# A change to a kernel

A Trainium2 kernel in Tile for eight cores. Each change is traced through the code before it is run; then its result is given, and at the end why.

## The inputs

From the reference program:

~~~python
kernel_name = 'mk_perceiver_d1_seqx_r2_0a805f'
~~~

The reference program's inputs, by name, type and shape, before any split over the cores:

~~~text
x: bfloat16 [64, 32, 512]
ctx_768: bfloat16 [64, 257, 384]
L0_xattn_w_q: bfloat16 [512, 1024]
L0_xattn_w_k: bfloat16 [384, 1024]
L0_xattn_w_v: bfloat16 [384, 1024]
L0_xattn_w_o: bfloat16 [1024, 512]
L0_xattn_b_o: bfloat16 [512]
L0_attn_w_attn: bfloat16 [512, 1536]
L0_attn_w_proj: bfloat16 [512, 512]
L0_attn_decay_raw: bfloat16 [16]
L0_ffn_w1: bfloat16 [512, 2048]
L0_ffn_b1: bfloat16 [2048]
L0_ffn_w2: bfloat16 [2048, 512]
L0_ffn_b2: bfloat16 [512]
~~~

## The kernel

This version passes the check below.

~~~python
import numpy as np
import concourse.tile as tile
from concourse import mybir
from concourse.masks import make_identity
F32 = mybir.dt.float32
BF16 = mybir.dt.bfloat16
FP16 = mybir.dt.float16
I32 = mybir.dt.int32
I16 = mybir.dt.int16
ACT = mybir.ActivationFunctionType
OP = mybir.AluOpType
AX = mybir.AxisListType
E = mybir.EngineType
NB = 8
T = 32
C = 512
DC = 384
KV = 257
H = 16
GROUP = [list(range(8))]
RND = 49152.0
def input_shard_spec():
    eight = ("core_a", "core_b", "hbm")
    return {"x": (eight, None, None), "ctx_768": (eight, None, None)}
def kernel(tc, ins, outs):
    nc = tc.nc
    pe, dve, act, pool, sp = nc.tensor, nc.vector, nc.scalar, nc.gpsimd, nc.sync
    out = outs[0]
    x_d = ins["x"][:, :, :].flatten_outer_dims().rearrange("(n p) c -> p n c", p=128)
    ctx_d = ins["ctx_768"]
    def w_view(name, p=128):
        return ins[name][:, :].rearrange("(k p) n -> p k n", p=p)
    dist = np.maximum(np.arange(T)[:, None] - np.arange(T)[None, :], 0)
    l1p_np = np.tile(np.log1p(dist.astype(np.float32)), (4, 1)).astype(np.float32)
    caus_np = np.tile(np.where(np.arange(T)[None, :] > np.arange(T)[:, None], -1e30, 0.0), (4, 1)).astype(np.float32)
    l1p_d = nc.inline_tensor(l1p_np, name="l1p_tab")
    caus_d = nc.inline_tensor(caus_np, name="caus_tab")
    with (
        tc.tile_pool(name="w", bufs=1) as wp,
        tc.tile_pool(name="a", bufs=1) as ap,
        tc.tile_pool(name="wk", bufs=2) as wk,
        tc.psum_pool(name="ps", bufs=1) as ps,
    ):
        def psS(tag="S"):
            return ps.tile([128, 2, 512], F32, name="psS", tag=tag, bufs=2 if tag == "S" else 1)
        def psT(tag="u"):
            return ps.tile([128, 1024], BF16, name="psT", tag=tag)
        def psM(tag="u"):
            return ps.tile([128, 512], F32, name="psM", tag=tag)
        xb = ap.tile([128, 2, C], BF16, name="xb")
        sp.dma_start(out=xb[:, 0, :], in_=x_d[:, 0, :])
        act.dma_start(out=xb[:, 1, :], in_=x_d[:, 1, :])
        ctxa = ap.tile([128, NB, 2, DC], BF16, name="ctxa", tag="ctxa")
        ctx = [ctxa[:, b, :, :] for b in range(NB)]
        def load_ctx(b):
            sp.dma_start(out=ctx[b], in_=ctx_d[b, 0:256, :].rearrange("(k p) d -> p k d", p=128))
        wqk = [wp.tile([128, 7, 256], BF16, name=f"wqk{r}", tag=f"w1_{r}") for r in range(4)]
        wq = [t[:, 0:4, :] for t in wqk]
        wkk = [t[:, 4:7, :] for t in wqk]
        def load_qk(r):
            sp.dma_start(out=wkk[r], in_=w_view("L0_xattn_w_k")[:, :, r * 256:(r + 1) * 256])
            sp.dma_start(out=wq[r], in_=w_view("L0_xattn_w_q")[:, :, r * 256:(r + 1) * 256])
        ctxl = ap.tile([8, DC], BF16, name="ctxl")
        dr = wp.tile([128, H], BF16, name="dr")
        l1p = wp.tile([128, T], F32, name="l1p")
        caus = wp.tile([128, T], F32, name="caus")
        ctxlb = wp.tile([128, NB, DC], BF16, name="ctxlb", tag="w2")
        load_qk(0)
        act.dma_start(out=ctxl[:], in_=ctx_d[:, 256, :])
        load_ctx(0)
        act.dma_start(out=dr[:], in_=ins["L0_attn_decay_raw"][:].partition_broadcast(128))
        load_ctx(1)
        act.dma_start(out=l1p[:], in_=l1p_d[:, :])
        act.dma_start(out=caus[:], in_=caus_d[:, :])
        load_ctx(2)
        load_ctx(3)
        sp.dma_start(out=ctxlb[:], in_=ctx_d[:, 256, :].partition_broadcast(128))
        load_qk(1)
        load_qk(2)
        load_qk(3)
        wv = wp.tile([128, 3, 1024], BF16, name="wv")
        sp.dma_start(out=wv[:], in_=w_view("L0_xattn_w_v"))
        for b in range(4, NB):
            load_ctx(b)
        bo_b = wp.tile([128, C], BF16, name="bo_b")
        sp.dma_start(out=bo_b[:], in_=ins["L0_xattn_b_o"][:].partition_broadcast(128))
        wo = wp.tile([128, 8, C], BF16, name="wo", tag="wo")
        sp.dma_start(out=wo[:], in_=w_view("L0_xattn_w_o"))
        wa = wp.tile([128, 4, 3 * C], BF16, name="wa", tag="wa")
        sp.dma_start(out=wa[:], in_=w_view("L0_attn_w_attn"))
        wpj = wp.tile([128, 4, C], BF16, name="wpj")
        sp.dma_start(out=wpj[:], in_=w_view("L0_attn_w_proj"))
        ident = wp.tile([128, 128], BF16, name="ident")
        make_identity(nc, ident[:])
        nhalf = wp.tile([128, 2], F32, name="nhalf")
        pool.memset(nhalf[:], -0.5)
        ones = wp.tile([128, 128], BF16, name="ones")
        dve.memset(ones[:], 1.0)
        b2r = wp.tile([128, C], BF16, name="b2r")
        pool.memset(b2r[:], 0.0)
        for g in range(2):
            pw = psM("tu"[g])
            for i in range(22):
                pe.matmul(pw[:, 0:128], ones[:], ones[:], start=True, stop=True)
        def layernorm(src, dstT, col, tag="u", split=False):
            st = wk.tile([128, 6], F32, name="ln_st")
            dve.bn_stats(st[:], src)
            mv = wk.tile([128, 2], F32, name="ln_mv")
            dve.bn_aggr(mv[:], st[:])
            ve = wk.tile([128, 1], F32, name="ln_ve")
            dve.tensor_scalar(ve[:], mv[:, 1:2], 1e-5, None, op0=OP.add)
            rs = wk.tile([128, 1], F32, name="ln_rs")
            pool.tensor_tensor(rs[:], ve[:], nhalf[:, 0:1], op=OP.pow)
            if split:
                yield
            xn = wk.tile([128, C], BF16, name="ln_xn")
            dve.tensor_scalar(xn[:], src, mv[:, 0:1], rs[:, 0:1], op0=OP.subtract, op1=OP.mult)
            yield
            pt = psT(tag)
            for k in range(4):
                pe.transpose(pt[:, k * 128:(k + 1) * 128], xn[:, k * 128:(k + 1) * 128], ident[:])
            (dve.tensor_copy if split else act.copy)(dstT[:, :, col:col + 128], pt[:, 0:512].rearrange("p (k t) -> p k t", k=4))
            yield
        def layernorm2(src, dstT):
            mv = wk.tile([128, 2, 2], F32, name="ln2_mv", bufs=1)
            ve = wk.tile([128, 2], F32, name="ln2_ve", bufs=1)
            rs = wk.tile([128, 2], F32, name="ln2_rs", bufs=1)
            for n in range(2):
                st = wk.tile([128, 6], F32, name="ln_st")
                dve.bn_stats(st[:], src[:, n, :])
                dve.bn_aggr(mv[:, n, :], st[:])
            dve.tensor_scalar(ve[:], mv[:, :, 1], 1e-5, None, op0=OP.add)
            pool.tensor_tensor(rs[:], ve[:], nhalf[:], op=OP.pow)
            for n in range(2):
                xn = wk.tile([128, C], BF16, name="ln_xn")
                dve.tensor_scalar(xn[:], src[:, n, :], mv[:, n, 0:1], rs[:, n:n + 1], op0=OP.subtract, op1=OP.mult)
                pt = psT("tu"[n])
                for k in range(4):
                    pe.transpose(pt[:, k * 128:(k + 1) * 128], xn[:, k * 128:(k + 1) * 128], ident[:])
                dve.tensor_copy(dstT[:, :, n * 128:(n + 1) * 128], pt[:, 0:512].rearrange("p (k t) -> p k t", k=4))
        def run(gen):
            for _ in gen:
                pass
        xnT = ap.tile([128, 4, 256], BF16, name="xnT")
        ctxTa = ap.tile([128, NB, 3, KV], BF16, name="ctxTa", tag="ctxTa")
        ctxT = [ctxTa[:, b, :, :] for b in range(NB)]
        ctxlT = ap.tile([128, 3, NB], BF16, name="ctxlT")
        def prep_last():
            pt = psT()
            for d in range(3):
                pe.transpose(pt[:, d * 8:(d + 1) * 8], ctxl[:, d * 128:(d + 1) * 128], ident[0:8, 0:8])
            dve.tensor_copy(ctxlT[:], pt[:, 0:24].rearrange("p (d b) -> p d b", d=3))
        def prep_ctx(b, tag="t"):
            pt = psT(tag)
            for d in range(3):
                for k in range(2):
                    pe.transpose(pt[:, d * 256 + k * 128:d * 256 + (k + 1) * 128], ctx[b][:, k, d * 128:(d + 1) * 128], ident[:])
            cp = act.copy if b % 2 else dve.tensor_copy
            cp(ctxT[b][:, :, 0:256], pt[:, 0:768].rearrange("p (d k) -> p d k", d=3))
            pool.tensor_copy(ctxT[b][:, :, 256:257], ctxlT[:, :, b:b + 1])
        def sub_ctx(b):
            eng = dve if b < 2 else pool
            eng.tensor_tensor(ctx[b], ctx[b], ctxlb[:, b:b + 1, :].to_broadcast([128, 2, DC]), op=OP.subtract)
        qkT = [ap.tile([128, 3, NB, 128], BF16, name=f"qkT{r}", tag=f"qkT{r}") for r in range(4)]
        pcT = [[ap.tile([128, 3, 4, 128], BF16, name=f"pcT{n}_{r}", tag=f"pcT{n}_{r}") for r in range(4)] for n in range(2)]
        wkTs = {}
        def make_wkT(r):
            wkT = wkTs[r] = wk.tile([128, 2, DC], BF16, name="wkT")
            pt = psT("u")
            for m in range(2):
                for d in range(3):
                    o = m * DC + d * 128
                    pe.transpose(pt[:, o:o + 128], wkk[r][:, d, m * 128:(m + 1) * 128], ident[:])
            dve.tensor_copy(wkT[:], pt[:, 0:768].rearrange("p (m d) -> p m d", m=2))
        def make_qk(r):
            wkT = wkTs[r]
            qT = wk.tile([128, 2, 256], BF16, name="qT")
            pm = psM("t")
            for m in range(2):
                for k in range(4):
                    pe.matmul(pm[:, m * 256:(m + 1) * 256], wq[r][:, k, m * 128:(m + 1) * 128], xnT[:, k, :],
                              start=(k == 0), stop=(k == 3))
            for m in range(2):
                if r == 0 and m == 1:
                    dve.tensor_scalar(qT[:, m, :], pm[:, m * 256:(m + 1) * 256], 0.125, None, op0=OP.mult)
                elif r == 0:
                    act.mul(qT[:, m, :], pm[:, m * 256:(m + 1) * 256], 0.125)
            if r:
                act.mul(qT[:], pm[:].rearrange("p (m t) -> p m t", m=2), 0.125)
            for d in range(3):
                S = psS()
                for m in range(2):
                    for par in range(2):
                        p = slice(64 * par, 64 * par + 64)
                        pe.matmul(S[:, par, m * 256:(m + 1) * 256], wkT[p, m, d * 128:(d + 1) * 128], qT[p, m, :],
                                  start=True, stop=True)
                cp = dve.tensor_copy if d == 1 else act.copy
                cp(qkT[r][:, d, :, :].rearrange("p b (j t) -> p j b t", j=4),
                   S[:].rearrange("p a (m b t) -> p (a m) b t", m=2, b=NB))
        units = [(b0, r) for r in range(4) for b0 in (0, 2)] + [(b0, r) for r in range(4) for b0 in (4, 6)]
        live = {}
        def stage_a(u):
            b0, r = units[u]
            S = psS()
            for i in range(2):
                for d in range(3):
                    pe.matmul(S[:, i, 0:KV], qkT[r][:, d, b0 + i, :], ctxT[b0 + i][:, d, :], start=(d == 0), stop=(d == 2))
            nmx = wk.tile([128, 2], F32, name="nmx", bufs=4)
            dve.tensor_reduce(nmx[:], S[:, :, 0:KV], axis=AX.X, op=OP.max, negate=True)
            P = wk.tile([128, 2, KV + 3], BF16, name="P", bufs=4)
            sm = wk.tile([128, 2], F32, name="sm", bufs=4)
            rsm = wk.tile([128, 2], F32, name="rsm", bufs=4)
            for i in range(2):
                act.activation(P[:, i, 0:KV], S[:, i, 0:KV], ACT.Exp, bias=nmx[:, i:i + 1], accum_out=sm[:, i:i + 1])
            dve.reciprocal(rsm[:], sm[:])
            for i in range(2):
                (dve, pool)[i].tensor_scalar(P[:, i, 0:256], P[:, i, 0:256], rsm[:, i:i + 1], None, op0=OP.mult)
            live[u] = P
        def stage_c(u):
            P = live[u]
            pt = psT("t")
            PT = wk.tile([128, 4, 128], BF16, name="PT", bufs=3)
            for i in range(2):
                for k in range(2):
                    o = (i * 2 + k) * 128
                    pe.transpose(pt[:, o:o + 128], P[:, i, k * 128:(k + 1) * 128], ident[:])
            cp = dve.tensor_copy if u < 12 else act.copy
            cp(PT[:], pt[:, 0:512].rearrange("p (k r) -> p k r", k=4))
            live[u] = PT
        def stage_d(u):
            b0, r = units[u]
            PT = live.pop(u)
            O = psS("O")
            for i in range(2):
                for d in range(3):
                    for k in range(2):
                        pe.matmul(O[:, i, d * 128:(d + 1) * 128], ctx[b0 + i][:, k, d * 128:(d + 1) * 128], PT[:, i * 2 + k, :],
                                  start=(k == 0), stop=(k == 1))
            act.copy(pcT[b0 // 4][r][:, :, b0 % 4:b0 % 4 + 2, :].rearrange("p d b r -> p b d r"),
                     O[:, :, 0:DC].rearrange("p b (d r) -> p b d r", d=3))
        vl = ap.tile([128, 8, NB], F32, name="vl")
        def make_vl():
            pm = psM()
            for i in range(8):
                for d in range(3):
                    pe.matmul(pm[:, i * 8:(i + 1) * 8], wv[:, d, i * 128:(i + 1) * 128], ctxlT[:, d, :], start=(d == 0), stop=(d == 2))
            dve.tensor_copy(vl[:], pm[:, 0:64].rearrange("p (i b) -> p i b", i=8))
        oT = [ap.tile([128, 8, 128], BF16, name=f"oT{n}") for n in range(2)]
        x1 = [ap.tile([128, C], F32, name=f"x1_{n}") for n in range(2)]
        PARTS = ((0, 4), (4, 6), (6, 8))
        def xproj(n, g, pm=None):
            if g == 0:
                pool.tensor_tensor(x1[n][:], xb[:, n, :], bo_b[:], op=OP.add)
            h0, h1 = PARTS[g]
            w = h1 - h0
            pm = psM("u") if pm is None else pm
            for i in range(w):
                hp = h0 + i
                r, m = hp // 2, hp % 2
                for d in range(3):
                    for par in range(2):
                        h = hp * 2 + par
                        o = (par * 2 + m) * T
                        pe.matmul(pm[par * 64:par * 64 + 64, i * 128:(i + 1) * 128], wv[:, d, h * 64:(h + 1) * 64],
                                  pcT[n][r][:, d, :, o:o + T], start=(d == 0), stop=(d == 2))
            dve.tensor_tensor(oT[n][:, h0:h1, :].rearrange("p i (b t) -> p i b t", b=4),
                              pm[:, 0:w * 128].rearrange("p (i b t) -> p i b t", i=w, b=4),
                              vl[:, h0:h1, n * 4:(n + 1) * 4].unsqueeze(3).to_broadcast([128, w, 4, T]), op=OP.add)
        def wo_first(n, pm=None):
            pm = psM("u") if pm is None else pm
            for i in range(4):
                pe.matmul(pm[:], oT[n][:, i, :], wo[:, i, :], start=(i == 0), stop=False)
            return pm
        def wo_last(n, pm):
            for i in range(4, 8):
                pe.matmul(pm[:], oT[n][:, i, :], wo[:, i, :], start=False, stop=(i == 7))
            dve.tensor_tensor(x1[n][:], pm[:], x1[n][:], op=OP.add)
        def late_proj(n, pm):
            xproj(n, 2, psM("t")[:, 0:256])
            yield
            wo_last(n, pm)
            yield
        mask = ap.tile([128, 4, 4, T], F32, name="mask")
        def make_mask():
            ab = ap.tile([128, H], F32, name="dk_ab")
            act.activation(ab[:], dr[:], ACT.Abs)
            ex = ap.tile([128, H], F32, name="dk_ex")
            act.activation(ex[:], ab[:], ACT.Exp, scale=-1.0)
            lg = ap.tile([128, H], F32, name="dk_lg")
            act.activation(lg[:], ex[:], ACT.Ln, bias=1.0)
            mx = ap.tile([128, H], F32, name="dk_mx")
            pool.tensor_scalar(mx[:], dr[:], 0.0, None, op0=OP.max)
            dec = ap.tile([128, H], F32, name="dk_dec")
            pool.tensor_tensor(dec[:], mx[:], lg[:], op=OP.add)
            dperm = dec[:].rearrange("p (q s) -> p s q", s=4)
            for s in range(4):
                pool.tensor_tensor(mask[:, s, :, :], dperm[:, s, :].unsqueeze(2).to_broadcast([128, 4, T]),
                                   l1p[:].unsqueeze(1).to_broadcast([128, 4, T]), op=OP.mult)
            act.activation(mask[:], mask[:], ACT.Ln, bias=1.0)
            for s in range(4):
                pool.tensor_tensor(mask[:, s, :, :], caus[:].unsqueeze(1).to_broadcast([128, 4, T]), mask[:, s, :, :], op=OP.subtract)
        x2 = x1
        SC = float(1.0 / np.sqrt(np.float32(32.0)))
        mhl = ap.tile([128, 2, 4 * 4 * T], BF16, name="mhl")
        def split_mask():
            flat = mask[:].rearrange("p s h k -> p (s h k)")
            pool.tensor_copy(mhl[:, 0, :], flat)
            pool.tensor_tensor(mhl[:, 1, :], flat, mhl[:, 0, :], op=OP.subtract)
        def selfattn(n, fine):
            xT = wk.tile([128, 4, 128], BF16, name="saxT")
            yield from layernorm(x1[n][:], xT, 0, split=fine)
            qk = wk.tile([128, 8, 128], BF16, name="saqk")
            for g in range(2):
                pm = psS("OS"[g])[:, 0, :] if fine else psM() if g == 0 else psS()[:, 0, :]
                for i in range(4):
                    for k in range(4):
                        c0 = (g * 4 + i) * 128
                        pe.matmul(pm[:, i * 128:(i + 1) * 128], wa[:, k, c0:c0 + 128], xT[:, k, :], start=(k == 0), stop=(k == 3))
                if g == 0:
                    dve.tensor_scalar(qk[:, 0:4, :], pm[:, 0:512].rearrange("p (i t) -> p i t", i=4), SC, None, op0=OP.mult)
                elif fine:
                    act.copy(qk[:, 4:6, :], pm[:, 0:256].rearrange("p (i t) -> p i t", i=2))
                    dve.tensor_copy(qk[:, 6:8, :], pm[:, 256:512].rearrange("p (i t) -> p i t", i=2))
                else:
                    act.copy(qk[:, 4:8, :], pm[:, 0:512].rearrange("p (i t) -> p i t", i=4))
                yield
            if fine:
                warm = wk.tile([128, 1], F32, name="sawarm", bufs=1)
                act.activation(warm[:], nhalf[:, 0:1], ACT.Exp)
            sc = wk.tile([128, 4, 4, T], F32, name="sasc")
            pT = wk.tile([128, H * T], BF16, name="sapT")
            hs = [sc[:, s2 * 2:s2 * 2 + 2, :, :].rearrange("p s h k -> p (s h) k") for s2 in range(2)]
            mx = [wk.tile([128, 2, 4], F32, name="samx") for _ in hs]
            ssum = [wk.tile([128, H // 2], F32, name="sasum") for _ in hs]
            rsum = [wk.tile([128, H // 2], F32, name="sarsum") for _ in hs]
            pb = [wk.tile([128, H * T // 2], BF16, name="sapb") for _ in hs]
            def wide8(t):
                return t[:].unsqueeze(2).to_broadcast([128, H // 2, T])
            def value():
                pm = psM()
                for k in range(4):
                    pe.matmul(pm[:, 0:512], xT[:, k, :], wa[:, k, 1024:1536], start=(k == 0), stop=(k == 3))
                V = wk.tile([128, C], BF16, name="saV")
                return pm, V
            if fine:
                pm, V = value()
            Ss = []
            def top(i):
                dve.tensor_reduce(mx[i][:], Ss[i][:, :, 0:128].rearrange("p s (h k) -> p s h k", h=4), axis=AX.X, op=OP.max)
            def less(i):
                dve.tensor_tensor(sc[:, i * 2:i * 2 + 2, :, :], Ss[i][:, :, 0:128].rearrange("p s (h k) -> p s h k", h=4),
                                  mx[i][:].unsqueeze(3).to_broadcast([128, 2, 4, T]), op=OP.subtract)
                act.activation(hs[i], hs[i], ACT.Exp)
            for s2 in range(2):
                S = psS("OS"[s2] if fine else "S")
                Ss.append(S)
                for ss in range(2):
                    for j in range(2):
                        o = (s2 * 2 + ss) * 128
                        pe.matmul(S[:, ss, 0:128], ident[:], mhl[:, j, o:o + 128], start=(j == 0), stop=False)
                if fine and s2 == 0:
                    continue
                for i in ((0, 1) if fine else (s2,)):
                    for hq in range(4):
                        for b in range(4):
                            for ss in range(2):
                                s = i * 2 + ss
                                r = slice(32 * s, 32 * s + 32)
                                cb = slice(32 * b, 32 * b + 32)
                                pe.matmul(Ss[i][cb, ss, hq * 32:(hq + 1) * 32], qk[r, hq, cb], qk[r, 4 + hq, cb], start=False, stop=(hq == 3),
                                          tile_position=(32 * s, 32 * b))
                if not fine:
                    top(s2)
                    less(s2)
                yield
            if fine:
                for i in range(2):
                    top(i)
                for i in range(2):
                    less(i)
            else:
                pm, V = value()
            act.copy(V[:], pm[:, 0:512])
            yield
            for i in range(2):
                dve.tensor_reduce(ssum[i][:], hs[i], axis=AX.X, op=OP.add)
            for i in range(2):
                dve.reciprocal(rsum[i][:], ssum[i][:])
            for i in range(2):
                dve.tensor_tensor(pb[i][:].rearrange("p (h k) -> p h k", h=H // 2), hs[i], wide8(rsum[i]), op=OP.mult)
            for i in range(2):
                dve.transpose(pT[:, i * 256:(i + 1) * 256], pb[i][:])
            yield
            yT = wk.tile([128, 4, 128], BF16, name="sayT")
            for b2 in range(2):
                Y = psS("OS"[b2] if fine else "S")
                for hq in range(4):
                    for s in range(4):
                        for bb in range(2):
                            b = b2 * 2 + bb
                            r = slice(32 * b, 32 * b + 32)
                            h = 4 * hq + s
                            j = 4 * s + hq
                            pe.matmul(Y[32 * s:32 * s + 32, bb, hq * 32:(hq + 1) * 32], V[r, h * 32:(h + 1) * 32],
                                      pT[r, j * 32:(j + 1) * 32], start=True, stop=True, tile_position=(32 * b, 32 * s))
                cp = dve.tensor_copy if fine and b2 else act.copy
                cp(yT[:, :, b2 * 64:(b2 + 1) * 64].rearrange("p h (b q) -> p b h q", b=2),
                   Y[:, :, 0:128].rearrange("p b (h q) -> p b h q", h=4))
                yield
            pm = psM()
            for k in range(4):
                pe.matmul(pm[:], yT[:, k, :], wpj[:, k, :], start=(k == 0), stop=(k == 3))
            dve.tensor_tensor(x2[n][:], pm[:], x1[n][:], op=OP.add)
            yield
        yo = [[ap.tile([128, 256], BF16, name=f"yo{n}_{c}") for c in range(2)] for n in range(2)]
        def ffn(n, sizes, tags, script):
            xT = wk.tile([128, 4, 128], BF16, name="ffxT")
            yield from layernorm(x2[n][:], xT, 0, "tu"[n], split=(n == 1))
            yT = ap.tile([128, 16, 128], BF16, name=f"ffyT{n}", tag=f"qkT{n + 1}")
            po = psM("tu"[n])
            st = {}
            ng = len(sizes)
            starts = [sum(sizes[:g]) for g in range(ng)]
            def up(g):
                w = sizes[g] * 128
                S = psS(tags[g % len(tags)])
                for i in range(sizes[g]):
                    f = starts[g] + i
                    o = S[:, 0, i * 128:(i + 1) * 128]
                    for k in range(4):
                        pe.matmul(o, w1[k][:, f * 128:(f + 1) * 128], xT[:, k, :], start=(k == 0), stop=False)
                    pe.matmul(o, b1r[:, f * 128:(f + 1) * 128], ones[:], start=False, stop=True)
                st[g] = S
            def fixed(g):
                w = sizes[g] * 128
                nn = nbuf[n][:, g % (4 - n), 0:w]
                act.mul(nn, st[g][:, 0, 0:w], 256.0)
                st[g] = [nn]
            def knot(g):
                w = sizes[g] * 128
                nn = st[g][0]
                fb = ap.tile([128, 3, 512], FP16, name="ffn_b", tag=f"pcT{n}_{g % 4}")
                ff, g0, g1 = fb[:, 0, :].bitcast(I16), fb[:, 1, :], fb[:, 2, :]
                kk = kbuf[:, g % 2, 0:w]
                dve.tensor_scalar(kk, nn, -64, None, op0=OP.bitwise_and)
                st[g] = [ff[:, 0:w], g0[:, 0:w], g1[:, 0:w], kk, nn]
            def frac(g):
                ff, g0, g1, kk, nn = st[g]
                dve.tensor_scalar(ff, nn.bitcast(I16)[:, 0::2], 63, None, op0=OP.bitwise_and)
            def gelu(g):
                ff, g0, g1, kk, nn = st[g]
                act.activation(g0, kk, ACT.Gelu, scale=1.0 / 256)
                act.activation(g1, kk, ACT.Gelu, scale=1.0 / 256, bias=0.25)
            slow = (0, 1, 2) if n == 0 else (1, 2)
            def diff(g):
                ff, g0, g1, kk, nn = st[g]
                (pool if g in slow else dve).tensor_tensor(g1, g1, g0, op=OP.subtract)
            def edge(g):
                ff, g0, g1, kk, nn = st[g]
                (pool if g in slow else dve).tensor_tensor(g1, ff, g1, op=OP.mult)
            def total(g):
                ff, g0, g1, kk, nn = st[g]
                dve.scalar_tensor_tensor(g0, g1, 1.0 / 64, g0, op0=OP.mult, op1=OP.add)
            def rnd(g):
                ff, g0, g1, kk, nn = st.pop(g)
                dve.tensor_scalar(yT[:, starts[g]:starts[g] + sizes[g], :].rearrange("p a t -> p (a t)"), g0, RND, RND, op0=OP.add, op1=OP.subtract)
            def down(g):
                if g == 0:
                    pe.matmul(po[:], ones[:], b2r[:], start=True, stop=False)
                for f in range(starts[g], starts[g] + sizes[g]):
                    pe.matmul(po[:], yT[:, f, :], w2[:, f, :], start=False, stop=(g == last and f == starts[g] + sizes[g] - 1))
            last = [int(t[1]) for t in script.split() if t[0] == "d"][-1]
            fns = {"u": up, "M": fixed, "K": knot, "F": frac, "g": gelu, "d": down, "D": diff, "E": edge, "S": total, "R": rnd}
            for token in script.split():
                fns[token[0]](int(token[1]))
                yield
            q = wk.tile([128, C], F32, name="ffq", bufs=1)
            for h in range(2):
                c = slice(h * 256, h * 256 + 256)
                act.activation(q[:, c], po[:, c], ACT.Copy, bias=RND)
                dve.scalar_tensor_tensor(yo[n][h][:], q[:, c], RND, x2[n][:, c], op0=OP.subtract, op1=OP.add)
            yield
        out_v = out[:, :, :].rearrange("(r h b) t c -> h (b t) r c", r=8, h=2)
        def gather(n):
            parts = [every[n][:, h, :, :] for h in range(2)]
            with tc.collective(replica_groups=GROUP, shared_outs=parts, sems=2) as cc:
                incs = [cc.remote_dma_broadcast_einops(parts[h], yo[n][h][:], remote_sem=cc.sems[h], repeat="R p f -> S p R f")
                        for h in range(2)]
                for h in range(2):
                    cc.wait_inc(cc.sems[h], incs[h], acquire=[parts[h]])
            for h in range(2):
                (sp, act)[h if n else 0].dma_start(out=out_v[n][:, :, h * 256:(h + 1) * 256], in_=parts[h])
        make_wkT(0)
        layernorm2(xb, xnT)
        make_mask()
        make_qk(0)
        prep_last()
        prep_ctx(0, "t")
        prep_ctx(1, "u")
        x0 = None
        def chain(*gens):
            for g in gens:
                yield from g
        def step(gen, k=1, ahead=0):
            for _ in range(k):
                if ahead:
                    with tc.high_priority(offset=ahead):
                        end = next(gen, 1) is not None
                else:
                    end = next(gen, 1) is not None
                if end:
                    return False
            return True
        NU = len(units)
        for s in range(NU + 3):
            if s < NU:
                stage_a(s)
            if s == 0:
                prep_ctx(2, "t")
                prep_ctx(3, "u")
            if s % 2 == 0 and s // 2 + 1 < 4:
                make_wkT(s // 2 + 1)
                make_qk(s // 2 + 1)
            if 1 <= s < 5:
                sub_ctx(s - 1)
            if 3 <= s < 7:
                prep_ctx(s + 1, "u")
            if 7 <= s < 11:
                sub_ctx(s - 3)
            if s == 5:
                make_vl()
                split_mask()
            if s == 9:
                w1 = [wp.tile([128, 2048], BF16, name=f"w1_{k}", tag=f"w1_{k}") for k in range(4)]
                for k in range(4):
                    sp.dma_start(out=w1[k][:], in_=ins["L0_ffn_w1"][k * 128:(k + 1) * 128, :])
            if s == 12:
                w2 = wp.tile([128, 16, C], BF16, name="w2", tag="w2")
                sp.dma_start(out=w2[:], in_=w_view("L0_ffn_w2"))
                b1r = ap.tile([128, 2048], BF16, name="b1r", tag="qkT0")
                pool.memset(b1r[:], 0.0)
                sp.dma_start(out=b1r[0:1, :], in_=ins["L0_ffn_b1"][:].unsqueeze(0))
                sp.dma_start(out=b2r[0:1, :], in_=ins["L0_ffn_b2"][:].unsqueeze(0))
            if s == 11:
                x0 = chain(late_proj(0, wo0), selfattn(0, False))
            if x0 is not None:
                step(x0, {11: 2, 12: 2, 13: 0, 14: 2, 15: 4, 16: 3, 17: 0, 18: 0}[s], 300)
            if 0 <= s - 2 < NU:
                stage_c(s - 2)
            if 0 <= s - 3 < NU:
                stage_d(s - 3)
            if s == 8:
                xproj(0, 0)
            if s == 9:
                xproj(0, 1)
            if s == 10:
                wo0 = wo_first(0)
            if s == 15:
                xproj(1, 0)
            if s == 16:
                run(x0)
                nbuf = [ap.tile([128, 4 - n, 512], I32, name=f"nbuf{n}", tag=("ctxTa", "qkT3")[n]) for n in range(2)]
                kbuf = wp.tile([128, 2, 512], I32, name="kbuf")
                f0 = ffn(0, (4, 4, 4, 4), ("S",), "u0 M0 u1 M1 K0 g0 F0 K1 g1 F1 D0 E0 D1 E1 u2 M2 u3 K2 M3 S0 R0 g2 S1 D2 d0 R1 K3 g3 d1 F2 E2 F3 D3 E3 S3 R3 d3 S2 R2 d2")
                late = psS("S")
                wo1 = wo_first(1, late[:, 1, :])
                xproj(1, 1, late[:, 0, 0:256])
            if s == 17:
                step(f0, 2)
                hot = wk.tile([128, 1], F32, name="gelu_hot", bufs=1)
                tc.keep_in_program_order(act.activation(hot[:], nhalf[:, 0:1], ACT.Gelu))
        every = [wp.tile([128, 2, 8, 256], BF16, name="every0", tag="wa"), ap.tile([128, 2, 8, 256], BF16, name="every1", tag="ctxa")]
        def last_proj():
            xproj(1, 2, late[:, 0, 256:512])
            yield
            wo_last(1, wo1)
            yield
        x1g = chain(last_proj(), selfattn(1, True))
        f1 = ffn(1, (2, 4, 4, 4, 2), ("S", "S", "O"), "u0 M0 u1 K0 g0 M1 F0 u2 K1 g1 F1 D1 E1 D0 M2 E0 u3 K2 S0 F2 g2 R0 M3 u4 D2 E2 K3 g3 F3 M4 d0 K4 S1 g4 R1 F4 D3 d1 E3 S2 R2 S3 D4 d2 E4 R3 S4 d3 R4 d4")
        def warm_clock(k):
            pm = psS("O")
            for i in range(k):
                pe.matmul(pm[:, 0, :], ones[:], wo[:, 0, :], start=True, stop=True)
        def script(text):
            for token in text.split():
                if token == "h":
                    act.activation(hot[:], nhalf[:, 0:1], ACT.Gelu)
                elif token[0] == "w":
                    warm_clock(int(token[1:]))
                else:
                    step({"x": x1g, "f": f0, "g": f1}[token[0]], 1, 0 if token[0] == "f" else 600)
        with tc.manual_schedule(engines={E.DVE, E.Activation, E.Pool, E.PE}):
            script("x:a1 x:a2 f:u0 f:M0 x:b1 f:u1 f:M1 x:b2 w1 x:T f:K0 f:g0 f:F0 f:K1 x:c1 x:c2 f:g1 f:F1 f:D0 f:E0 f:D1 f:E1 x:e x:m f:u2 f:M2 h f:u3 x:n f:K2 x:h1 x:h2 f:M3 f:S0 f:R0 f:g2 f:S1 f:D2 x:i w1 f:d0 w2 g:b1 f:R1 f:K3 f:g3 f:d1 g:b2 g:T")
            script("w1 g:u0 f:F2 f:E2 g:M0 f:F3 g:u1 f:D3 g:K0 g:g0 f:E3 g:M1 f:S3 g:F0 g:u2 f:R3 g:K1 g:g1 f:d3 f:S2 g:F1 g:D1 g:E1 f:R2 g:D0 g:M2 g:E0 g:u3 g:K2 g:S0 f:d2 g:F2 g:g2 g:R0 g:M3 g:u4 g:D2 g:E2 g:K3 g:g3 g:F3 g:M4 g:d0 g:K4 g:S1 f:fin")
        gather(0)
        with tc.manual_schedule(engines={E.DVE, E.Activation, E.Pool, E.PE}):
            script("g:g4 g:R1 g:F4 g:D3 g:d1 g:E3 g:S2 g:R2 g:S3 g:D4 g:d2 g:E4 g:R3 g:S4 g:d3 g:R4 g:d4 g:fin")
        gather(1)
~~~

## The check

Each version is built for the chip and then run in the instruction-level simulator with its race detector on. The run must end, and the outputs must be finite and agree with the reference within bounds. A version can fail by a data race, a semaphore race, a deadlock, NaN or inf, wrong values, a read of memory that it has not written, or a refusal by the build. The simulator fills memory that was never written with NaN and refuses most reads of bytes that still belong to an earlier tile. Tile gives a tile its slot at its first write; tiles of one tag take their slots in the order in which the code first writes them, while other ready work may be reordered; a deadlock over slots is found when the kernel is built.

## Change 1, to the kernel above

~~~diff
--- before.py
+++ after.py
@@ -342,8 +342,6 @@
                     pe.matmul(pm[:, 0:512], xT[:, k, :], wa[:, k, 1024:1536], start=(k == 0), stop=(k == 3))
                 V = wk.tile([128, C], BF16, name="saV")
                 return pm, V
-            if fine:
-                pm, V = value()
             Ss = []
             def top(i):
                 dve.tensor_reduce(mx[i][:], Ss[i][:, :, 0:128].rearrange("p s (h k) -> p s h k", h=4), axis=AX.X, op=OP.max)
@@ -373,13 +371,12 @@
                     top(s2)
                     less(s2)
                 yield
+            pm, V = value()
             if fine:
                 for i in range(2):
                     top(i)
                 for i in range(2):
                     less(i)
-            else:
-                pm, V = value()
             act.copy(V[:], pm[:, 0:512])
             yield
             for i in range(2):
@@ -547,7 +544,12 @@
                 step(x0, {11: 2, 12: 2, 13: 0, 14: 2, 15: 4, 16: 3, 17: 0, 18: 0}[s], 300)
             if 0 <= s - 2 < NU:
                 stage_c(s - 2)
-            if 0 <= s - 3 < NU:
+            if s == 18:
+                with tc.high_priority(offset=900):
+                    stage_d(15)
+                wo1 = wo_first(1, late[:, 1, :])
+                xproj(1, 1, late[:, 0, 0:256])
+            elif 0 <= s - 3 < NU:
                 stage_d(s - 3)
             if s == 8:
                 xproj(0, 0)
@@ -563,8 +565,6 @@
                 kbuf = wp.tile([128, 2, 512], I32, name="kbuf")
                 f0 = ffn(0, (4, 4, 4, 4), ("S",), "u0 M0 u1 M1 K0 g0 F0 K1 g1 F1 D0 E0 D1 E1 u2 M2 u3 K2 M3 S0 R0 g2 S1 D2 d0 R1 K3 g3 d1 F2 E2 F3 D3 E3 S3 R3 d3 S2 R2 d2")
                 late = psS("S")
-                wo1 = wo_first(1, late[:, 1, :])
-                xproj(1, 1, late[:, 0, 0:256])
             if s == 17:
                 step(f0, 2)
                 hot = wk.tile([128, 1], F32, name="gelu_hot", bufs=1)
@@ -576,7 +576,7 @@
             wo_last(1, wo1)
             yield
         x1g = chain(last_proj(), selfattn(1, True))
-        f1 = ffn(1, (2, 4, 4, 4, 2), ("S", "S", "O"), "u0 M0 u1 K0 g0 M1 F0 u2 K1 g1 F1 D1 E1 D0 M2 E0 u3 K2 S0 F2 g2 R0 M3 u4 D2 E2 K3 g3 F3 M4 d0 K4 S1 g4 R1 F4 D3 d1 E3 S2 R2 S3 D4 d2 E4 R3 S4 d3 R4 d4")
+        f1 = ffn(1, (2, 4, 4, 4, 2), ("S", "S", "O"), "u0 M0 u1 K0 g0 M1 F0 u2 K1 M2 g1 D1 E1 K2 D0 F1 E0 u3 F2 g2 S0 M3 R0 u4 D2 E2 K3 g3 F3 S1 M4 d0 R1 D3 K4 g4 d1 E3 S2 F4 R2 d2 S3 D4 R3 E4 d3 S4 R4 d4")
         def warm_clock(k):
             pm = psS("O")
             for i in range(k):
@@ -590,9 +590,9 @@
                 else:
                     step({"x": x1g, "f": f0, "g": f1}[token[0]], 1, 0 if token[0] == "f" else 600)
         with tc.manual_schedule(engines={E.DVE, E.Activation, E.Pool, E.PE}):
-            script("x:a1 x:a2 f:u0 f:M0 x:b1 f:u1 f:M1 x:b2 w1 x:T f:K0 f:g0 f:F0 f:K1 x:c1 x:c2 f:g1 f:F1 f:D0 f:E0 f:D1 f:E1 x:e x:m f:u2 f:M2 h f:u3 x:n f:K2 x:h1 x:h2 f:M3 f:S0 f:R0 f:g2 f:S1 f:D2 x:i w1 f:d0 w2 g:b1 f:R1 f:K3 f:g3 f:d1 g:b2 g:T")
-            script("w1 g:u0 f:F2 f:E2 g:M0 f:F3 g:u1 f:D3 g:K0 g:g0 f:E3 g:M1 f:S3 g:F0 g:u2 f:R3 g:K1 g:g1 f:d3 f:S2 g:F1 g:D1 g:E1 f:R2 g:D0 g:M2 g:E0 g:u3 g:K2 g:S0 f:d2 g:F2 g:g2 g:R0 g:M3 g:u4 g:D2 g:E2 g:K3 g:g3 g:F3 g:M4 g:d0 g:K4 g:S1 f:fin")
+            script("x:a1 x:a2 f:u0 f:M0 x:b1 f:u1 f:M1 x:b2 w1 x:T f:K0 f:g0 f:F0 f:K1 x:c1 f:g1 x:c2 f:F1 f:D0 f:E0 f:D1 f:E1 x:e x:m f:u2 f:M2 h f:u3 x:n f:K2 x:h1 x:h2 w2 f:M3 f:S0 f:R0 f:g2 f:S1 f:D2 x:i f:d0 g:b1 f:R1 f:K3 f:g3 f:d1 g:b2 g:T")
+            script("w1 g:u0 f:F2 f:E2 g:M0 f:F3 g:u1 f:D3 g:K0 g:g0 f:E3 g:M1 f:S3 g:F0 g:u2 g:K1 f:R3 g:M2 g:g1 f:d3 f:S2 g:D1 g:E1 g:K2 f:R2 g:D0 g:F1 g:E0 g:u3 g:F2 g:g2 f:d2 g:S0 g:M3 g:R0 g:u4 g:D2 g:E2 g:K3 f:fin")
         gather(0)
         with tc.manual_schedule(engines={E.DVE, E.Activation, E.Pool, E.PE}):
-            script("g:g4 g:R1 g:F4 g:D3 g:d1 g:E3 g:S2 g:R2 g:S3 g:D4 g:d2 g:E4 g:R3 g:S4 g:d3 g:R4 g:d4 g:fin")
+            script("g:g3 g:F3 g:S1 g:M4 g:d0 g:R1 w3 g:D3 g:K4 g:g4 g:d1 g:E3 w2 g:S2 g:F4 g:R2 g:d2 g:S3 g:D4 g:R3 g:E4 g:d3 g:S4 g:R4 g:d4 g:fin")
         gather(1)
~~~

### Trace

**Step 1. Hunks.**
- Hunks 1 and 2: in `selfattn` with `fine`, `value()` (PSUM tag "u", tile `saV`) moves from before the score matmuls to after the score loop.
- Hunk 3: at s == 18, `stage_d(15)` (tag "O") gets `high_priority(offset=900)`. `wo_first(1, late[:, 1, :])` and `xproj(1, 1, late[:, 0, 0:256])` follow it.
- Hunk 4: the same two calls leave s == 16, while `late = psS("S")` stays.
- Hunk 5: the inner script of `f1` is reordered. It touches `nbuf[1]`, `kbuf`, and the `fb` tiles on tags `pcT1_0` to `pcT1_3`.
- Hunks 6 and 7: the outer scripts are reordered. `x:c2` moves behind `f:g1`, the warm-up calls move, and the `g:` tokens are cut differently at `gather(0)`.

**Step 2. `value()` moved.** Does tag "u", one slot, still rotate? For `x1g` the yields are a1 a2, b1 b2 T, c1 c2, e, m, n, h1 h2, i. With `fine`, s2 = 0 leaves by `continue`, so the loop yields once.
- T writes `psT("u")`, and `dve.tensor_copy` drains it into `xT`.
- Token m now writes `psM("u")`, and `act.copy(V[:], pm[:, 0:512])` drains it in the same token.
- Token i takes "u" next, and g:T (the `layernorm` of `ffn(1)`) after that.

In the non-fine path `value()` used to follow the loop and still does, now in front of the same `act.copy`. `pm` and `V` are bound in both paths. The `pm` of the c tokens has been read by then. The drain into `V` closes this one.

**Step 3. Late accumulation.** `late` gets its slot at its first write, now at s = 18. Is another "S" tile first written between s = 16 and there? `stage_a` ends at s = 15, and `run(x0)` precedes `late`. At s = 17 `step(f0, 2)` runs only the two yields of the non-split layernorm, whose PSUM tag is "t". So the order of the "S" tiles is unchanged.

Operands: `wo_first(1)` reads `oT[1][:, 0:4]`, written by `xproj(1, 0)` at s = 15. `xproj(1, 1)` handles hp 4 and 5, so r = 2. That needs units 12 and 13, whose `stage_d` calls are at s = 15 and 16. `last_proj` reads `wo1` and `late` only when it is stepped, after the loop, so both names are bound.

**Step 4. Accumulation bits in `late`.** `late[:, 1, :]` and `late[:, 0, :]` are separate 2 KiB banks. The open `wo1` group in bank 1 therefore cannot be cleared by the starts of `xproj` in bank 0; the Trainium skill's PSUM page limits that clear to one bank and the quadrants written. In bank 0, `xproj(1, 2)` starts in columns 256:512 after columns 0:256 are complete. Its two `par` groups lie in different quadrants. No partial sum is lost.

**Step 5. Priority of `stage_d(15)`.** Can it overtake `stage_d(14)` on tag "O"? That tag has one slot, and its tiles are first written in code order. Its `PT` comes from `stage_c(15)` at s = 17, a true dependency. `live.pop(15)` finds it. The block changes timing only.

**Step 6. Warm-up tiles.** The new `w2` after `x:h2` writes an "O" tile. The previous "O" tile is `Y` of h1, drained by `act.copy` in h1, which stands before it in the script. `w3` and the later `w2` come after `u2` of `f1` took "O", and `M2` drains that in the second script. No cycle appears.

**Step 7. Token counts.** The outer letters are labels; what runs is the next token of the inner script.
- The `f:` tokens read u0 M0 u1 M1 K0 g0 F0 K1 g1 … g3 d1, then F2 E2 F3 D3 … d2 fin, equal to the unchanged inner string.
- The `g:` tokens start u0 M0 u1 K0 g0 M1 F0 u2 K1 M2 g1 D1 E1 K2 D0 F1 E0, reach K3 before `f:fin`, and resume with g3, ending at d4 fin. They equal the new inner string.

Labels and execution agree.

**Step 8. Buffers of `f1`.** `nbuf[1]` has three slots: M3 reuses slot 0 after K0 and F0, and M4 reuses slot 1 after K1 and F1. `kbuf` has two: K2 stands after g0, K3 after g1, K4 after g2. K0 and K1 stand after f:g2 and f:g3, the last readers from `f0`. The `fb` of g = 4 reuses `pcT1_0`, whose g = 0 tile ends at R0, ahead of g4. Reuse is in order.

**Step 9. Dataflow per group.** Each group needs K, then g and F, then D (after g), E (after D and F), S, R, d.
- Group 0: K0 g0 F0 … D0 … E0 … S0 … R0: in order.
- Group 1, from the new string: `K1 M2 g1 D1 E1 K2 D0 F1 E0`. The old string had `g1 F1 D1 E1`. Now E1 is traced before F1.
- Group 2: F2 g2 … D2 E2: in order.
- Group 3: g3 F3 … D3 … E3: in order.
- Group 4: g4 … F4 … D4 … E4: in order.

**Step 10. What E1 reads.** For n = 1, `slow = (1, 2)`, so E1 issues `pool.tensor_tensor(g1, ff, g1, op=OP.mult)`. Here `ff` is `fb[:, 0, :].bitcast(I16)`, columns 0:512 for a group of size 4. Does anything else write `fb[:, 0, :]`? `knot` only makes the view and writes `kk` in `kbuf`. `gelu` writes `fb[:, 1, :]` and `fb[:, 2, :]`, and `diff` writes `fb[:, 2, :]`. The only writer is `frac`, with `dve.tensor_scalar(ff, nn.bitcast(I16)[:, 0::2], 63, ...)`, and for group 1 that is F1, traced later.

Could dependency tracking repair the order? Tracking follows the traced order, so F1 becomes a write after E1's read and must wait for it. Under `manual_schedule` the Pool and DVE each keep only their own written order. The read comes first on every schedule.

What are those bytes? `fb` has tag `pcT1_1`. Its slot held `pcT1_1`, shape [128, 3, 4, 128] BF16, 3072 bytes per partition, the same as 3 × 512 FP16. The first 1024 bytes of the new tile are therefore still those of the old `pcT1_1`, which `stage_d` wrote. The new tile has its slot from the first gelu of g1, so nothing blocks the read.

**Step 11. Weighing.** Steps 2 to 8 leave no fault. Step 10 is certain: E1 of `ffn(1)` multiplies by `ff` before F1 fills it, on bytes still belonging to `pcT1_1`. The simulator refuses such a read. Were it let through, the values of 512 columns of the hidden layer would be wrong, but that comes later. No earlier deadlock or race was found. The forecast is a refused read of another tile's data.

Verdict before the run: it reads memory that it has not written, or goes out of bounds (chance of passing: 3 in 100).

### Result

The version read memory that it had not written, or went out of bounds.

~~~text
concourse.bass_interp.WorkerFailure: Worker process crashed during simulation: 1 (exit code 1), 2 (exit code 1), 3 (exit code 1), 4 (exit code 1), 5 (exit code 1), 6 (exit code 1), 7 (exit code 1), 8 (exit code 1)
Worker 1 raised RuntimeError: Attempt to read data for sbuf tensor ffn_b_2011 (id: 222) accessed memory that's potentially conflicting with
- pcT1_1_219 (line 165, id: 38)
(The other workers' errors are in this exception's `raised`, and on stderr.)
~~~

## Trying a fix

Step 10 found this fault: `ffn_b_2011` is the group 1 `fb` of `ffn(1)`, and `pcT1_1_219` is the earlier tile of tag `pcT1_1`. The repair moves E1 behind F1, which keeps the changed order of the other tokens, and relabels the outer script to match.

~~~diff
--- before.py
+++ after.py
@@ -577,5 +577,5 @@
             yield
         x1g = chain(last_proj(), selfattn(1, True))
-        f1 = ffn(1, (2, 4, 4, 4, 2), ("S", "S", "O"), "u0 M0 u1 K0 g0 M1 F0 u2 K1 M2 g1 D1 E1 K2 D0 F1 E0 u3 F2 g2 S0 M3 R0 u4 D2 E2 K3 g3 F3 S1 M4 d0 R1 D3 K4 g4 d1 E3 S2 F4 R2 d2 S3 D4 R3 E4 d3 S4 R4 d4")
+        f1 = ffn(1, (2, 4, 4, 4, 2), ("S", "S", "O"), "u0 M0 u1 K0 g0 M1 F0 u2 K1 M2 g1 D1 K2 D0 F1 E1 E0 u3 F2 g2 S0 M3 R0 u4 D2 E2 K3 g3 F3 S1 M4 d0 R1 D3 K4 g4 d1 E3 S2 F4 R2 d2 S3 D4 R3 E4 d3 S4 R4 d4")
         def warm_clock(k):
             pm = psS("O")
@@ -592,5 +592,5 @@
         with tc.manual_schedule(engines={E.DVE, E.Activation, E.Pool, E.PE}):
             script("x:a1 x:a2 f:u0 f:M0 x:b1 f:u1 f:M1 x:b2 w1 x:T f:K0 f:g0 f:F0 f:K1 x:c1 f:g1 x:c2 f:F1 f:D0 f:E0 f:D1 f:E1 x:e x:m f:u2 f:M2 h f:u3 x:n f:K2 x:h1 x:h2 w2 f:M3 f:S0 f:R0 f:g2 f:S1 f:D2 x:i f:d0 g:b1 f:R1 f:K3 f:g3 f:d1 g:b2 g:T")
-            script("w1 g:u0 f:F2 f:E2 g:M0 f:F3 g:u1 f:D3 g:K0 g:g0 f:E3 g:M1 f:S3 g:F0 g:u2 g:K1 f:R3 g:M2 g:g1 f:d3 f:S2 g:D1 g:E1 g:K2 f:R2 g:D0 g:F1 g:E0 g:u3 g:F2 g:g2 f:d2 g:S0 g:M3 g:R0 g:u4 g:D2 g:E2 g:K3 f:fin")
+            script("w1 g:u0 f:F2 f:E2 g:M0 f:F3 g:u1 f:D3 g:K0 g:g0 f:E3 g:M1 f:S3 g:F0 g:u2 g:K1 f:R3 g:M2 g:g1 f:d3 f:S2 g:D1 g:K2 f:R2 g:D0 g:F1 g:E1 g:E0 g:u3 g:F2 g:g2 f:d2 g:S0 g:M3 g:R0 g:u4 g:D2 g:E2 g:K3 f:fin")
         gather(0)
         with tc.manual_schedule(engines={E.DVE, E.Activation, E.Pool, E.PE}):
~~~

E1 on Pool now follows F1 on DVE and D1 on Pool, so `ff` is written before it is read. Both strings keep their token counts, and S1, M4 and R1 still come later. The other groups already have F before E. The new risk is one Pool wait on an earlier DVE instruction, which closes no cycle. A fault hidden in the third script or the gathers remains possible but unlikely. Chance of passing: 92 in 100.

The patched version was refused by the build.

~~~text
(TensorTensor: I-1669)Source Kernel "test_kernel:timed_kernel"File "kernel.py",line 457 [INTERNAL_ERROR] [NCC_IBIR766] Instruction I-1669 (TensorTensor) cannot run on engine Pool: the Pool engine does not support a mixed int/float TensorTensor (in0=int16, in1=float16). This is an instruction-specific engine requirement. Please check if the opcode is allowed to run on this engine with this exact instruction configuration. - Please open a support ticket at https:/issues/new. You may also be able to obtain more information using the 'XLA_IR_DEBUG' and 'XLA_HLO_DEBUG' environment variables.
~~~

### A second try, on top of the first

The refused read is no longer reported, but whether the simulation ran is not shown, so E1 behind F1 is neither confirmed nor refuted. The build names another fault. Line 457, counted with the shift of three lines from change 1, is the `tensor_tensor(g1, ff, g1, op=OP.mult)` in `edge`. It multiplies `ff`, bitcast to I16, by the FP16 `g1`, which is the message's in0=int16, in1=float16. `slow` sends it to Pool for groups 0, 1 and 2 of `ffn(0)` and 1 and 2 of `ffn(1)`. Neither change 1 nor the first try touches that line, and the kernel above has it too. This repair takes all five multiplications off Pool. The other groups already run this operation on DVE, so `edge` goes there; `diff` has only FP16 operands and stays.

~~~diff
--- before.py
+++ after.py
@@ -455,5 +455,5 @@
             def edge(g):
                 ff, g0, g1, kk, nn = st[g]
-                (pool if g in slow else dve).tensor_tensor(g1, ff, g1, op=OP.mult)
+                dve.tensor_tensor(g1, ff, g1, op=OP.mult)
             def total(g):
                 ff, g0, g1, kk, nn = st[g]
~~~

No Pool instruction then mixes integer and float inputs; the remaining Pool `tensor_tensor` calls take float operands. E on DVE waits for D on Pool, which is traced earlier in every group, so the manual order closes no cycle. F still precedes E, and the values follow the same formula. What weighs against it is that the refused line was already in the kernel, so another refusal or a simulated fault may still be hidden. Chance of passing: 82 in 100.

The patched version passed the check.

The run confirms that both patches together satisfy the check. It does not prove the first edit alone, and the patched version was not run on a chip. The order edit cures the early read: `ff` is written before E1. Moving E to DVE removes the mixed operands, but gives up Pool's share of these multiplications. F1 could also have gone back in front of D1.

## Why change 1 failed

The deciding rule for the read is the simulator's, stated under the check: it refuses most reads of bytes that still belong to an earlier tile. Before the change, `g1 F1 D1 E1` protected these lines.

The second fault has a rule of its own, as the build's message puts it: the Pool engine does not support a mixed int/float TensorTensor, here the multiplication with in0=int16 and in1=float16. The order of the tokens has no bearing on it, and DVE is accepted for the same operation.

On a chip (not run) E1 would multiply by old bf16 bits read as int16, and F1 would come too late, so the code points to wrong values.

The trace in hindsight. The forecast was right, by the right cause. Steps 9 and 10 decided it, and both hold. Step 1 miscounts the hunks: the diff has six, and both changed parts of the outer scripts stand in the sixth, so there is no hunk 7. Nothing in the forecast rests on that count.

The result settles that no slot deadlock stopped the version before the simulation. It does not settle that the build for the chip accepts every instruction: the first try was refused over a line that neither change 1 nor that try touched. The trace named no such fault, and neither did the first forecast. The kernel above carries the same line and is given as passing; the runs do not explain that difference.

What came later in `f1`, such as the reuse of `pcT1_0` by group 4, was untested by the failing run. In the patched version it passes.

To carry over. When a script of pipeline stages is reordered, list for each group which stage writes each part of its scratch tile, and check that every part is written before its first read; here `frac` had to precede `edge`. Check also that each engine accepts the operand types it is given, in unchanged lines too.
